# A change to a kernel

A Trainium2 kernel in Tile. Each change is traced through the code before it is run; then its result is given, and at the end why.

## The inputs

From the reference program:

~~~python
kernel_name = 'mk_decoder_postln_d1_seqx_r4_0f63d9'
~~~

The reference program's inputs, by name, type and shape:

~~~text
x: float32 [4, 512, 512]
ctx_1024: float32 [4, 512, 256]
L0_attn_Wq: float32 [512, 512]
L0_attn_Wk: float32 [512, 512]
L0_attn_Wv: float32 [512, 512]
L0_attn_Wo: float32 [512, 512]
L0_attn_rms_w: float32 [512]
L0_xattn_in_proj_w: float32 [512, 256]
L0_xattn_conv_w: float32 [512, 1, 4]
L0_xattn_conv_b: float32 [512]
L0_xattn_x_proj_w: float32 [48, 512]
L0_xattn_dt_proj_w: float32 [512, 16]
L0_xattn_dt_proj_b: float32 [512]
L0_xattn_A_log: float32 [512, 16]
L0_xattn_D: float32 [512]
L0_ffn_router_weight: float32 [64, 512]
L0_ffn_gate_up_proj: float32 [64, 512, 384]
L0_ffn_down_proj: float32 [64, 192, 512]
~~~

## The kernel

This version passes the check below. Parts that the changes do not touch are left out, as marked.

~~~python
from contextlib import ExitStack
import concourse.bass as bass
import concourse.tile as tile
from concourse import mybir
from concourse.bass import IndirectOffsetOnAxis
from concourse._compat import with_exitstack
F32 = mybir.dt.float32
F32R = mybir.dt.float32r
BF16 = mybir.dt.bfloat16
I32 = mybir.dt.int32
AF = mybir.ActivationFunctionType
ALU = mybir.AluOpType
PSUM = bass.MemoryType.PSUM
DRAM = bass.MemoryType.DRAM
B, T, E = 4, 512, 512
H, D = 16, 32
P = 128
NT = T // P
NK = E // P
DM = 256
NS = 16
NE = 64
CAP = 256
NTOK = B * T
FI = 192
ROWS = NTOK + CAP
XW = E + NE
# ... lines 28 to 38 stand in the diff
@with_exitstack
def kernel_body(ctx: ExitStack, tc: tile.TileContext, i: dict, out: bass.AP):
    nc = tc.nc
    def pool(name, bufs=1, space=None, stack=ctx):
        if space is None:
            return stack.enter_context(tc.tile_pool(name=name, bufs=bufs))
        return stack.enter_context(tc.tile_pool(name=name, bufs=bufs, space=space))
    dram = pool("dram", 1, DRAM)
    cp = pool("const")
    xext = dram.tile([ROWS, XW], F32, name="xext")
    ya = dram.tile([ROWS, E], F32, name="ya")
    slot_ids = dram.tile([NSLOT, 1], I32, name="slot_ids")
    ident = cp.tile([P, P], F32, name="ident")
    nc.sync.dma_start(ident, i["c_ident"])
    ph1 = ExitStack()
# ... lines 54 to 68 stand in the diff
def unordered(tc, writes, x):
    for w in writes[1:]:
        tc.declare_no_dep(x.ins, w.ins, reason="rows differ")
    after(tc, x, writes[0])
# ... lines 73 to 83 stand in the diff
    w1 = pool("w1", 1, stack=st)
    sb = pool("sb1", 1, stack=st)
    ps = pool("ps1", 1, PSUM, stack=st)
    dram = pool("dram1", 1, DRAM, stack=st)
    xdram = dram.tile([B, NS, T], F32, name="xdram")
    def mm(name):
        return ps.tile([P, 512], F32, tag="mm", name=name, bufs=2)
    def ma(name):
        return ps.tile([P, 512], F32, tag="ma", name=name, bufs=1)
    turnn = [0]
    def mp(name, first=False):
        turnn[0] += 1
        if first and turnn[0] % 3:
            return ps.tile([P, 512], F32, tag="st", name=name, bufs=2)
        return ps.tile([P, 512], F32, tag="mp", name=name, bufs=1)
    ctxs = {}
    def load_ctx(b):
        for h in range(2):
            c = sb.tile([P, NT, P], F32, tag="ctx", name="ctx", bufs=CTXB)
            nc.sync.dma_start(c, i["ctx_1024"][b, :, h * P : (h + 1) * P].rearrange("(t p) e -> p t e", p=P))
            ctxs[b, h] = c
    def mf(name):
        return ps.tile([P, 512], F32, tag="mf", name=name, bufs=1)
# ... lines 107 to 110 left out
    def wsplit(name, src):
        hi = w1.tile([P, NK, E], F32R, name=name + "h")
        lo = w1.tile([P, NK, E], F32R, name=name + "l")
        for k in range(0, NK, 2):
            raw = sb.tile([P, NK, SEG], F32, tag="db", name="raw", bufs=RING)
            raw = raw.rearrange("p k l -> p (k l)")[:, 0 : 2 * E].rearrange("p (k e) -> p k e", k=2)
            nc.sync.dma_start(raw, src[:, k : k + 2, :])
            nc.scalar.copy(hi[:, k : k + 2, :], raw)
            nc.gpsimd.tensor_tensor(lo[:, k : k + 2, :], raw, hi[:, k : k + 2, :].bitcast(F32), ALU.subtract)
        return hi, lo
    eps = w1.tile([P, 1], F32, name="eps")
    nc.vector.memset(eps, 1e-5)
    l1pb = w1.tile([P, 1], F32, name="l1pb")
    nc.vector.memset(l1pb, L1P[1])
    l1pt = w1.tile([P, 1], F32, name="l1pt")
    nc.vector.memset(l1pt, 200.0)
    ones1 = w1.tile([P, 1], F32, name="ones1")
    nc.vector.memset(ones1, 1.0)
    winT = w1.tile([P, 2, E], F32, name="winT")
    xpT = w1.tile([P, NK, 48], F32, name="xpT")
    rtT = w1.tile([P, NK, NE], F32, name="rtT")
    dtwS = w1.tile([80, E], F32R, name="dtwS")
    dtS = w1.tile([80, T], F32R, name="dtS")
    nc.gpsimd.memset(dtwS.bitcast(F32), 0.0)
    nc.gpsimd.memset(dtS.bitcast(F32), 0.0)
    def layernorm(dst, src, tmp, ssum, tag):
# ... lines 137 to 161 stand in the diff
        def proj(dst, w):
            n = 0
            for xj, wj in ((xh, w[0]), (xh, w[1]), (xl, w[0])):
# ... lines 165 to 174 stand in the diff
            pr = pq4[:, :, :, 0:8]
            m2 = sb.tile([P, H, 2, 8], F32, tag="m2", name="m2", bufs=1)
            cb = cosT[:, t : t + 1, :].rearrange("p o (j d) -> p o j d", j=2).to_broadcast([P, H, 2, 8])
# ... lines 178 to 188 stand in the diff
        qr, kr = rot
# ... lines 190 to 195 stand in the diff
        if t > 0:
            qTd = sb.tile([P, E], F32, tag="qTd", name="qTd", bufs=2)
            nc.vector.tensor_tensor(qTd, pt, qdec.rearrange("p g c -> p (g c)"), ALU.mult)
        yield
# ... lines 200 to 205 stand in the diff
            k3 = kr.rearrange("p (h d) -> p h d", h=H)
            nc.gpsimd.tensor_tensor(k3, k3, kdec.rearrange("p (h o) -> p h o", o=1).to_broadcast([P, H, 32]), ALU.mult)
        qkvs[b, t] = (qT, qTd, kT, kr, v)
        yield
    def attn_b(b, t):
# ... lines 211 to 239 stand in the diff
                kv = sb.tile([P, NK, P], F32, tag="kv", name="kv", bufs=1)
                nc.vector.tensor_tensor(kv, pk3, bdb, ALU.mult)
                kvs[b] = kv
            else:
                nkv = sb.tile([P, E], F32, tag="sm", name="nkv", bufs=2).rearrange("p (g c) -> p g c", g=NK)
# ... lines 245 to 268 stand in the diff
    def prep(b):
        ctxT = sb.tile([P, 2, T], F32, tag="ctxT", name="ctxT", bufs=1)
        if b > 0:
            load_ctx(b)
        for h in range(2):
            c = ctxs.pop((b, h))
# ... lines 275 to 310 stand in the diff
        yield
    halves = {}
    def prep_half(b, h):
        u = us[b]
        cols = slice(h * HL, (h + 1) * HL)
        dt = sb.tile([P, NK, HL], F32, tag="dt", name="dt", bufs=2)
        dtu = sb.tile([P, NK, HL], F32, tag="dtu", name="dtu", bufs=2)
        for k in range(0, NK, 2):
# ... lines 319 to 325 stand in the diff
        for t in (2 * h, 2 * h + 1):
# ... lines 327 to 335 stand in the diff
            if t % 2:
                halves[b, h] = (dt, dtu, acc)
            yield
    def softplus(dst, src, k):
        ax = sb.tile([P, 2, HL], F32, tag="ax", name="ax", bufs=1)
        e = sb.tile([P, 2, HL], F32, tag="e", name="e", bufs=1)
        pl = sb.tile([P, 2, HL], F32, tag="pl", name="pl", bufs=1)
        mk = sb.tile([P, 2, HL], mybir.dt.uint8, tag="mk", name="mk", bufs=1)
# ... lines 344 to 363 stand in the diff
    convw = wtile("convw", [P, NK, 4], i["L0_xattn_conv_w"].rearrange("(k p) o w -> p k (o w)", p=P), nc.scalar)
    convb = wtile("convb", [P, NK], i["L0_xattn_conv_b"].rearrange("(k p) -> p k", p=P))
    xpw = sb.tile([48, E], F32, tag="qT", name="xpw", bufs=2)
    nc.scalar.dma_start(xpw, i["L0_xattn_x_proj_w"])
    dtw = sb.tile([P, NK, 16], F32, tag="kT", name="dtw", bufs=2)
    nc.sync.dma_start(dtw, i["L0_xattn_dt_proj_w"].rearrange("(k p) n -> p k n", p=P))
    dtb = wtile("dtb", [P, NK], i["L0_xattn_dt_proj_b"].rearrange("(k p) -> p k", p=P), nc.scalar)
    aA = wtile("aA", [P, NK, NS], i["L0_xattn_A_log"].rearrange("(k p) n -> p k n", p=P))
    dD = wtile("dD", [P, NK], i["L0_xattn_D"].rearrange("(k p) -> p k", p=P), nc.scalar)
    for h in range(2):
        pt = mm("pt_win")
        for k in range(NK):
            nc.tensor.transpose(pt[:, k * P : (k + 1) * P], win[:, k, h * P : (h + 1) * P], ident)
        nc.scalar.copy(winT[:, h, :], pt)
    pt = mm("pt_xp")
    for k in range(NK):
        nc.tensor.transpose(pt[:, k * 48 : (k + 1) * 48], xpw[:, k * P : (k + 1) * P], ident[:48, :48])
    nc.scalar.copy(xpT.rearrange("p k n -> p (k n)"), pt[:, 0 : NK * 48])
    pt = mm("pt_dt")
    for k in range(NK):
        nc.tensor.transpose(pt[0:16, k * P : (k + 1) * P], dtw[:, k, :], ident)
    nc.scalar.copy(dtwS[0:16, :], pt[0:16, :])
    nc.vector.tensor_tensor(dtwS[64:80, :], pt[0:16, :], dtwS[0:16, :].bitcast(F32), ALU.subtract)
# ... lines 387 to 392 stand in the diff
    wk = wsplit("wk", i["L0_attn_Wk"].rearrange("(k p) n -> p k n", p=P))
    wv = wsplit("wv", i["L0_attn_Wv"].rearrange("(k p) n -> p k n", p=P))
    dmT = wtile("dmT", [P, H, P], i["c_dmT"])
    qdec = wtile("qdec", [P, NK, P], i["c_qdec"], nc.scalar)
    kdec = wtile("kdec", [P, H], i["c_kdec"], nc.scalar)
    rck = wtile("rck", [P, NK], i["c_rck"], nc.scalar)
    bdm = wtile("bdm", [P, P], i["c_bd"], nc.scalar)
    wo = wtile("wo", [P, NK, E], i["L0_attn_Wo"].rearrange("(k p) n -> p k n", p=P))
    rw = wtile("rw", [P, NK], i["L0_attn_rms_w"].rearrange("(k p) -> p k", p=P), nc.scalar)
    rt = sb.tile([NE, E], F32, tag="aT", name="rt", bufs=1)
    nc.scalar.dma_start(rt, i["L0_ffn_router_weight"])
    drain(prep(0))
    drain(prep_half(0, 0))
    for k in range(NK):
        nc.vector.tensor_scalar(wo[:, k, :], wo[:, k, :], rw[:, k : k + 1], None, ALU.mult)
    pt = mm("pt_rt")
    for k in range(NK):
        nc.tensor.transpose(pt[:, k * NE : (k + 1) * NE], rt[:, k * P : (k + 1) * P], ident[:NE, :NE])
    nc.scalar.copy(rtT.rearrange("p k n -> p (k n)"), pt[:, 0 : NK * NE])
    tri = w1.tile([P, P], BF16, name="tri")
    nc.gpsimd.dma_start(tri, i["c_tri"])
    onesb = w1.tile([P, P], BF16, name="onesb")
    nc.vector.memset(onesb, 1.0)
    ecol = wtile("ecol", [P, NE], i["c_ecol"])
    tokid = w1.tile([P, B * NT], I32, name="tokid")
    nc.gpsimd.iota(tokid, [[P, B * NT]], base=0, channel_multiplier=1)
    cnt = w1.tile([P, NE], BF16, name="cnt")
    nc.vector.memset(cnt, 0.0)
    ids0 = sb.tile([P, 2 * NE], I32, tag="sz", name="ids0", bufs=2)
    nc.gpsimd.iota(ids0, [[0, NE], [P, 2]], base=NTOK, channel_multiplier=1)
    slot_writes = [nc.sync.dma_start(slot_ids[:].rearrange("(p c) o -> p (c o)", p=P), ids0)]
    zero = sb.tile([P, E], F32, tag="sz", name="zero", bufs=2)
    nc.vector.memset(zero, 0.0)
    for r in range(CAP // P):
        rs = slice(NTOK + r * P, NTOK + (r + 1) * P)
        nc.sync.dma_start(xext[rs, 0:E], zero)
        nc.sync.dma_start(xext[rs, E:XW], zero[:, 0:NE])
        nc.sync.dma_start(ya[rs, :], zero)
    das = []
    for j in range(2):
        da = w1.tile([P, NK, SEG], F32, name=f"da{j}")
        nc.gpsimd.memset(da, 0.0)
# ... lines 435 to 477 stand in the diff
            x2, sz = acc[t - 2 * h], szs[t - 2 * h]
# ... lines 479 to 499 stand in the diff
            return sb.tile([P, NE], dt, tag="r_" + name, name="r_" + name, bufs=1)
        lg = s64("lg")
# ... lines 502 to 524 stand in the diff
        hi = lg
        nc.vector.tensor_scalar(hi, pos, 128.0, 1.0 - 128.0 * 128.0, ALU.is_ge, ALU.mult)
        ok = s64("ok")
        nc.vector.scalar_tensor_tensor(ok, pos, float(CAP), sel, ALU.is_lt, ALU.mult)
        nc.vector.scalar_tensor_tensor(hi, pos, 128.0, hi, ALU.mult, ALU.add)
        nc.vector.tensor_tensor(hi, ecol, hi, ALU.subtract)
        nc.vector.tensor_tensor(hi, hi, ok, ALU.mult)
        v8 = sb.tile([P, 8], F32, tag="v8", name="v8", bufs=1)
        nc.vector.max(v8, hi)
        rows = sb.tile([P, 8], I32, tag="rows", name="rows", bufs=3)
# ... lines 535 to 559 stand in the diff
            if b > 0:
                yield from prep(b)
                yield from prep_half(b, 0)
            yield from prep_half(b, 1)
    at = attn_all()
# ... lines 565 to 590 stand in the diff
    ps = pool("ps2", 1, PSUM, stack=st)
    ids = sb.tile([P, 2 * NE], I32, name="ids")
    ld = nc.sync.dma_start(ids, slot_ids[:].rearrange("(p c) o -> p (c o)", p=P))
    for w in slot_writes:
        after(tc, ld, w)
    gup = i["L0_ffn_gate_up_proj"]
    dwn = i["L0_ffn_down_proj"]
    NC2 = CAP // P
    raw, wts, rows, xts, pss, hs, outs, adds = {}, {}, {}, {}, {}, {}, {}, {}
    def load(e):
        wg = sb.tile([P, NK, 2 * FI], F32, tag="wg", name="wg", bufs=3)
        nc.sync.dma_start(wg, gup[e].rearrange("(k p) f -> p k f", p=P))
        wd = sb.tile([P, 2, E], F32, tag="wd", name="wd", bufs=3)
        nc.sync.dma_start(wd[:, 0, :], dwn[e, 0:P, :])
        nc.sync.dma_start(wd[0:64, 1, :], dwn[e, P:FI, :])
        raw[e] = (wg, wd)
    def gather(e, c):
        x = sb.tile([P, XW], F32, tag="xg", name="xg", bufs=8)
        nc.gpsimd.indirect_dma_start(
            out=x[:], out_offset=None, in_=xext[:],
            in_offset=IndirectOffsetOnAxis(ap=ids[:, 2 * e + c : 2 * e + c + 1], axis=0))
        rows[e, c] = x
    def wsplit(e, part):
# ... lines 614 to 622 left out
        if part in (0, 1):
            ks = slice(2 * part, 2 * part + 2)
            src = wgv[:, ks, :, 0:P]
            nc.scalar.copy(gh[:, ks, 0:2, :], src)
            nc.vector.tensor_tensor(gl[:, ks, 0:2, :], src, gh[:, ks, 0:2, :].bitcast(F32), ALU.subtract)
        elif part == 2:
            src = wgv[:, :, :, P:FI]
            h_ = gh[:, :, 2, :].rearrange("p k (j f) -> p k j f", j=2)
            nc.scalar.copy(h_, src)
            nc.vector.tensor_tensor(gl[:, :, 2, :].rearrange("p k (j f) -> p k j f", j=2), src, h_.bitcast(F32), ALU.subtract)
        elif part == 3:
            nc.scalar.copy(dh[:, 0, :], wd[:, 0, :])
            nc.vector.tensor_tensor(dl[:, 0, :], wd[:, 0, :], dh[:, 0, :].bitcast(F32), ALU.subtract)
        else:
            nc.scalar.copy(dh[0:64, 1, :], wd[0:64, 1, :])
            nc.vector.tensor_copy(dh[64:128, 1, :], wd[0:64, 1, :])
            nc.vector.tensor_tensor(dl[0:64, 1, :], wd[0:64, 1, :], dh[0:64, 1, :].bitcast(F32), ALU.subtract)
    def turn(e):
        pt = []
        for k in range(NK):
            if k % 2 == 0:
                pt.append(ps.tile([P, 2, CAP], F32, tag="pt", name="pt", bufs=2))
            for c in range(NC2):
                nc.tensor.transpose(pt[-1][:, k % 2, c * P : (c + 1) * P], rows[e, c][:, k * P : (k + 1) * P], ident)
        xts[e] = pt
    def xsplit(e):
        pt = xts[e]
        xh = sb.tile([P, NK, CAP], F32R, tag="xh", name="xh", bufs=2)
        xl = sb.tile([P, NK, CAP], F32R, tag="xl", name="xl", bufs=2)
        for k in range(0, NK, 2):
            nc.scalar.copy(xh[:, k : k + 2, :], pt[k // 2])
            nc.vector.tensor_tensor(xl[:, k : k + 2, :], pt[k // 2], xh[:, k : k + 2, :].bitcast(F32), ALU.subtract)
        xts[e] = (xh, xl)
    def up(e, j):
        gh, gl = wts[e][0:2]
        xh, xl = xts[e]
        if j == 0:
            pg = ps.tile([P, 2, CAP], F32, tag="pg", name="pg", bufs=2)
            pm = ps.tile([P, 512], F32, tag="pm", name="pm", bufs=2)
            pss[e] = (pg, pm)
        pg, pm = pss[e]
        dst = (pg[:, 0, :], pg[:, 1, :], pm[:, 0:CAP])[j]
        n = 0
        for wj, xj in ((gh, xh), (gl, xh), (gh, xl)):
            for k in range(NK):
                nc.tensor.matmul(dst, wj[:, k, j, :], xj[:, k, :], start=(n == 0), stop=(n == 3 * NK - 1))
                n += 1
    def act0(e):
        pg, pm = pss[e]
# ... lines 672 to 674 left out
        nc.vector.tensor_tensor(h0, pg[:, 1, :], s0, ALU.mult)
        hs[e] = [h0]
    def act1(e):
        pg, pm = pss[e]
# ... lines 679 to 681 left out
        nc.vector.tensor_tensor(h1[0:64, :], pm[64:128, 0:CAP], s1[64:128, :], ALU.mult)
        hs[e].append(h1)
    def hsplit0(e):
        h0 = hs[e][0]
        h0h = sb.tile([P, CAP], F32R, tag="h0h", name="h0h", bufs=2)
        h0l = sb.tile([P, CAP], F32R, tag="h0l", name="h0l", bufs=2)
        nc.scalar.copy(h0h, h0)
        nc.vector.tensor_tensor(h0l, h0, h0h.bitcast(F32), ALU.subtract)
        hs[e] = [h0h, h0l]
    def hsplit1(e):
        h1 = hs[e].pop()
        h1s = sb.tile([P, CAP], F32R, tag="h1s", name="h1s", bufs=2)
        nc.scalar.copy(h1s[0:64, :], h1[0:64, :])
        nc.vector.tensor_tensor(h1s[64:128, :], h1[0:64, :], h1s[0:64, :].bitcast(F32), ALU.subtract)
        hs[e].append(h1s)
    def down(e, c):
        dh, dl = wts[e][2:4]
        h0h, h0l, h1s = hs[e]
        cs = slice(c * P, (c + 1) * P)
        po = ps.tile([P, E], F32, tag="po", name="po", bufs=2)
# ... lines 702 to 707 left out
    def scatter(e, c):
        yo = sb.tile([P, E], F32, tag="yo", name="yo", bufs=6)
        nc.scalar.activation(yo, outs.pop((e, c)), AF.Copy, scale=rows.pop((e, c))[:, E + e : E + e + 1])
        w = nc.gpsimd.indirect_dma_start(
            out=ya[:], out_offset=IndirectOffsetOnAxis(ap=ids[:, 2 * e + c : 2 * e + c + 1], axis=0),
            in_=yo[:], in_offset=None, compute_op=ALU.add, bounds_check=ROWS - 1, oob_is_err=True)
        adds[e, c] = w
        if e > 0:
            if c == 1:
                tc.declare_no_dep(w.ins, adds[e, 0].ins, reason="rows differ")
            for cc in range(NC2):
                after(tc, w, adds[e - 1, cc])
    steps = ((load, 4), (gather, 3, 0), (gather, 3, 1), (up, 0, 0), (wsplit, 1, 0), (up, 0, 1), (act0, 0), (wsplit, 1, 1),
             (turn, 1), (hsplit0, 0), (xsplit, 1), (up, 0, 2), (wsplit, 1, 2), (act1, 0), (down, -1, 0), (wsplit, 1, 3), (hsplit1, 0),
             (scatter, -1, 0), (down, -1, 1), (wsplit, 1, 4), (scatter, -1, 1))
    with tc.manual_schedule():
        for j in range(-4, NE + 1):
            for f, d, *args in steps:
                if 0 <= j + d < NE:
                    f(j + d, *args)
    eps = sb.tile([P, 1], F32, name="eps2")
    nc.vector.memset(eps, 1e-5)
    tc.keep_in_program_order(nc.scalar.preload_act_table_set("natural_log_exp_and_others"))
    G = 4
    yv = ya[0:NTOK, :].rearrange("(g c p) d -> g p c d", p=P, c=G)
    ov = out.rearrange("b t d -> (b t) d").rearrange("(g c p) d -> g p c d", p=P, c=G)
    fin = []
    for g in range(NTOK // (G * P)):
        a = sb.tile([P, G, E], F32, tag="fa", name="fa", bufs=4)
        ld = (nc.sync, nc.scalar)[g % 2].dma_start(a, yv[g])
        for c in range(NC2):
            after(tc, ld, adds[NE - 1, c])
        fin.append(a)
    for g, a in enumerate(fin):
        mv = sb.tile([P, G, 2], F32, tag="mv", name="mv", bufs=2)
        for c in range(G):
            st6 = sb.tile([P, 6], F32, tag="st6", name="st6", bufs=4)
# ... lines 745 to 751 stand in the diff
        for c in range(G):
            if c % 2:
                nc.vector.tensor_scalar(o[:, c, :], a[:, c, :], mv[:, c, 0:1], r[:, c : c + 1], ALU.subtract, ALU.mult)
            else:
                nc.scalar.activation(o[:, c, :], a[:, c, :], AF.Identity, bias=nb[:, c : c + 1], scale=r[:, c : c + 1])
        (nc.sync, nc.scalar)[g % 2].dma_start(ov[g], o)
_INS = ["x", "ctx_1024", "L0_attn_Wq", "L0_attn_Wk", "L0_attn_Wv", "L0_attn_Wo", "L0_attn_rms_w",
        "L0_xattn_in_proj_w", "L0_xattn_conv_w", "L0_xattn_conv_b", "L0_xattn_x_proj_w", "L0_xattn_dt_proj_w",
        "L0_xattn_dt_proj_b", "L0_xattn_A_log", "L0_xattn_D", "L0_ffn_router_weight", "L0_ffn_gate_up_proj",
        "L0_ffn_down_proj"]
_OUTS = [((4, 512, 512), "float32")]
def _consts():
    import numpy as np
    f = np.float32
    freq = (f(1.0 / 1024.0) ** np.linspace(0.0, 1.0, 8, dtype=f)).astype(f)
    theta = np.arange(T, dtype=f)[:, None] * freq[None, :]
    cos = np.cos(theta.astype(f)).astype(f)
    sin = np.sin(theta.astype(f)).astype(f)
    ct = np.concatenate([cos, cos], 1).reshape(NT, P, 16).transpose(1, 0, 2)
    sn = np.concatenate([-sin, sin], 1).reshape(NT, P, 16).transpose(1, 0, 2)
    start = 2.0 ** (-2.0 ** (-(4 - 3)))
    slopes = np.array([start * start**k for k in range(H)], dtype=f)
    r = np.exp(-slopes).astype(f).astype(np.float64)
    c = np.arange(P)
# ... lines 776 to 778 left out
    dmT = np.where(diff[None] >= 0, r[:, None, None] ** np.maximum(diff, 0)[None], 0.0).astype(f)
    bd = (c[:, None] // 32 == c[None, :] // 32).astype(f)
    rC = (r ** 128.0).astype(f)
    rck = np.stack([np.repeat(rC[4 * g : 4 * g + 4], 32) for g in range(NK)], 1).astype(f)
    q4 = np.stack([np.repeat(qdec[4 * g : 4 * g + 4], 32, axis=0) for g in range(NK)], 1)
    return {
        "c_ident": np.eye(P, dtype=f),
        "c_cos": ct, "c_sin": sn,
        "c_qdec": q4, "c_kdec": kdec.T, "c_rck": rck, "c_bd": bd,
        "c_dmT": dmT.reshape(NK, 4, P, P).transpose(1, 0, 2, 3).reshape(H, P, P).transpose(1, 0, 2),
        "c_tri": (c[:, None] < c[None, :]).astype(f),
        "c_ecol": np.broadcast_to((BIG - 2.0 * np.arange(NE)).astype(f)[None, :], (P, NE)),
    }
def _build(nc, inputs):
    import numpy as np
    arrays, aps = {}, {}
    consts = _consts()
    for name in _INS + list(consts):
        a = np.ascontiguousarray(consts[name] if name in consts else inputs[name])
        arrays[f"in_{name}_dram"] = a
        aps[name] = nc.dram_tensor(f"in_{name}_dram", a.shape, mybir.dt.from_np(a.dtype), kind="ExternalInput").ap()
    outs = [nc.dram_tensor(f"out_{j}_dram", s, mybir.dt.from_np(np.dtype(d)), kind="ExternalOutput").ap()
# ... lines 801 to 804 left out
def kernel(**inputs):
    import concourse.bacc as bacc
    from concourse.bass_utils import run_bass_kernel_spmd
# ... lines 808 to 811 left out
~~~

## The check

Each version is built for the chip and then run in the instruction-level simulator with its race detector on. The run must end, and the outputs must be finite and agree with the reference within bounds. A version can fail by a data race, a semaphore race, a deadlock, NaN or inf, wrong values, a read of memory that it has not written, or a refusal by the build. The simulator fills memory that was never written with NaN and refuses most reads of bytes that still belong to an earlier tile. Tile gives a tile its slot at its first write; tiles of one tag take their slots in the order in which the code first writes them, while other ready work may be reordered; a deadlock over slots is found when the kernel is built.

## Change 1, to the kernel above

~~~diff
--- before.py
+++ after.py
@@ -28,11 +28,13 @@
 NSLOT = NE * CAP
 BIG = 32768.0
 L1P = (0.5709343914455971, -0.437830540460525, 0.8083043568124023)
-LEAD = 6
-YA = (24,) + (12,) * 7
-YP = (7, 7)
-RATE_F = 0.4
-F0 = 0
+LEAD = 36
+YA = (45,) + (36,) * 7
+YP = (25, 25)
+HOPA, HOPB = 18, 15
+SLOTS = 2 * B * NS
+RATE_F = (2.0, 3.0)
+FS = (2, 6)
 RING = 3
 CTXB = 1
 SCAT = 1
@@ -54,15 +56,20 @@
     slot_writes = mixer_body(tc, nc, i, pool, ph1, cp, ident, xext, ya, slot_ids)
     ph1.close()
     ffn_body(tc, nc, i, pool, ctx, cp, ident, xext, ya, slot_ids, out, slot_writes)
-def rsqrt_into(nc, pl, dst, var, eps, tag, n=1.0):
+def rsqrt_steps(nc, pl, dst, var, eps, tag, n=1.0):
     w = dst.shape[-1]
     v = pl.tile([P, 2, w], F32, tag=tag + "v", name=tag + "v", bufs=2)
     y, q = v[:, 0, :], v[:, 1, :]
     nc.scalar.activation(y, var, AF.Ln, bias=eps, scale=1.0 / n)
     nc.scalar.activation(y, y, AF.Exp, scale=-0.5)
+    yield
     nc.vector.scalar_tensor_tensor(q, var, n * 1e-5, y, ALU.add, ALU.mult)
     nc.vector.scalar_tensor_tensor(q, q, -0.5 / n, y, ALU.mult, ALU.mult)
     nc.vector.scalar_tensor_tensor(dst, q, 1.5, y, ALU.add, ALU.mult)
+def drain(g, n=10**9):
+    for _ in range(n):
+        if next(g, "end") == "end":
+            return
 def after(tc, a, b, sync=True):
     kind = mybir.DependencyClass.Sync if sync else mybir.DependencyClass.NoSync
     tc.add_manual_dep(a.ins, b.ins.name, mybir.DependencyInfo(kind, mybir.DependencyReason.DATA), reason="order")
@@ -73,11 +80,8 @@
     writes.append(x)
 def silu(tc, nc, *args):
     xs = [nc.scalar.activation(dst, src, AF.Silu) for dst, src in args]
-    with tc.high_priority():
-        y = nc.scalar.preload_act_table_set("natural_log_exp_and_others")
-    for x in xs:
-        after(tc, y, x, sync=False)
-    return y
+    y = nc.scalar.preload_act_table_set("natural_log_exp_and_others")
+    return xs, y
 HL = T // 2
 SEG = HL + 1
 def mixer_body(tc, nc, i, pool, st, cp, ident, xext, ya, slot_ids):
@@ -137,25 +141,27 @@
         ssq = sb.tile([P, 1], F32, tag=tag + "q", name="ssq", bufs=2)
         nc.scalar.activation(tmp, src, AF.Square, bias=ssum, scale=-float(E), accum_out=ssq)
         rs = sb.tile([P, 2], F32, tag=tag + "r", name="lnr", bufs=2)
-        rsqrt_into(nc, sb, rs[:, 0:1], ssq, eps, tag, float(E) ** 3)
+        yield from rsqrt_steps(nc, sb, rs[:, 0:1], ssq, eps, tag, float(E) ** 3)
         nc.vector.tensor_scalar(rs[:, 1:2], ssum, -1.0 / E, rs[:, 0:1], ALU.mult, ALU.mult)
+        yield
         nc.scalar.activation(dst, src, AF.Identity, bias=rs[:, 1:2], scale=rs[:, 0:1])
     def load_x(b, t):
         xt = sb.tile([P, E], F32, tag="xt", name="xt", bufs=2)
         nc.sync.dma_start(xt, i["x"][b, t * P : (t + 1) * P, :])
         xts[b, t] = xt
     x1s = {}
+    nextx = {}
     kvs = {}
     qkvs = {}
     def attn_a(b, t):
-        if (b, t) not in xts:
-            load_x(b, t)
         xt = xts[b, t]
         pt = ma("pt_x")
         for k in range(NK):
             nc.tensor.transpose(pt[:, k * P : (k + 1) * P], xt[:, k * P : (k + 1) * P], ident)
+        yield
         xh = sb.tile([P, E], F32R, tag="xh", name="xh", bufs=1)
         nc.scalar.copy(xh, pt)
+        yield
         xl = sb.tile([P, E], F32R, tag="xl", name="xl", bufs=1)
         nc.vector.tensor_tensor(xl, pt, xh.bitcast(F32), ALU.subtract)
         yield
@@ -165,10 +171,13 @@
                 for k in range(NK):
                     nc.tensor.matmul(dst, xj[:, k * P : (k + 1) * P], wj[:, k, :], start=(n == 0), stop=(n == 3 * NK - 1))
                     n += 1
+                    if n == 6:
+                        yield
+            yield
         rot = []
         for name, w in (("q", wq), ("k", wk)):
             pq = ma("p" + name)
-            proj(pq, w)
+            yield from proj(pq, w)
             r = sb.tile([P, H, 2, 16], F32, tag=name + "r", name=name + "r", bufs=1 + (name == "k"))
             pq4 = pq.rearrange("p (h j d) -> p h j d", h=H, j=2)
             nc.scalar.copy(r[:, :, :, 8:16], pq4[:, :, :, 8:16])
@@ -178,11 +187,11 @@
             sn = sinT[:, t : t + 1, :].rearrange("p o (j d) -> p o j d", j=2).to_broadcast([P, H, 2, 8])
             nc.vector.tensor_tensor(r[:, :, :, 0:8], pr, cb, ALU.mult)
             nc.vector.tensor_tensor(m2, pr, sn, ALU.mult)
+            yield
             nc.gpsimd.tensor_tensor(r[:, :, :, 0:8], r[:, :, :, 0:8], m2[:, :, ::-1, :], ALU.add)
             rot.append(r.rearrange("p h j d -> p (h j d)"))
-            yield
         pv = ma("pv")
-        proj(pv, wv)
+        yield from proj(pv, wv)
         v = sb.tile([P, E], F32, tag="v", name="v", bufs=2)
         nc.scalar.copy(v, pv)
         yield
@@ -190,6 +199,7 @@
         pt = ma("pt_q")
         for k in range(NK):
             nc.tensor.transpose(pt[:, k * P : (k + 1) * P], qr[:, k * P : (k + 1) * P], ident)
+        yield
         qT = sb.tile([P, E], F32, tag="qT", name="qT", bufs=2)
         nc.scalar.copy(qT, pt)
         qTd = None
@@ -200,6 +210,7 @@
         pt = ma("pt_k")
         for k in range(NK):
             nc.tensor.transpose(pt[:, k * P : (k + 1) * P], kr[:, k * P : (k + 1) * P], ident)
+        yield
         kT = sb.tile([P, E], F32, tag="kT", name="kT", bufs=2)
         nc.scalar.copy(kT, pt)
         if t < NT - 1:
@@ -211,29 +222,49 @@
         kv = kvs.get(b)
         qT, qTd, kT, kd, v = qkvs.pop((b, t))
         pa = ps.tile([P, 512], F32, tag="pa", name="pa", bufs=1)
-        if t > 0:
-            for g in range(NK):
-                gs = slice(g * P, (g + 1) * P)
-                nc.tensor.matmul(pa[:, gs], kv[:, g, :], qTd[:, gs], start=(g == 0), stop=False, skip_group_check=True)
-        for hh in range(4):
+        def scores(hh):
             hs = slice(hh * 32, hh * 32 + 32)
             sc = mm("sc")
             for g in range(NK):
                 gs = slice(g * P, (g + 1) * P)
                 nc.tensor.matmul(sc[:, gs], kT[hs, gs], qT[hs, gs], start=True, stop=True, tile_position=(hh * 32, 0))
+            return sc
+        def decay(hh, sc):
             sm = sb.tile([P, 512], F32, tag="sm", name="sm", bufs=2)
             nc.vector.tensor_tensor(sm, sc, dmT[:, 4 * hh : 4 * hh + 4, :].rearrange("p h c -> p (h c)"), ALU.mult)
+            return sm
+        def intra(hh, sm):
+            hs = slice(hh * 32, hh * 32 + 32)
             for g in range(NK):
                 gs = slice(g * P, (g + 1) * P)
                 h = 4 * g + hh
                 nc.tensor.matmul(pa[hs, gs], v[:, h * 32 : h * 32 + 32], sm[:, gs],
                                  start=(t == 0 and g == 0), stop=True, skip_group_check=True, tile_position=(0, hh * 32))
-            yield
+        scs, sms = {}, {}
+        for hh in range(6):
+            if hh == 0 and t > 0:
+                for g in range(NK):
+                    gs = slice(g * P, (g + 1) * P)
+                    nc.tensor.matmul(pa[:, gs], kv[:, g, :], qTd[:, gs], start=(g == 0), stop=False, skip_group_check=True)
+            if hh >= 2:
+                intra(hh - 2, sms.pop(hh - 2))
+            if 1 <= hh <= 4:
+                sms[hh - 1] = decay(hh - 1, scs.pop(hh - 1))
+            if hh < 4:
+                scs[hh] = scores(hh)
+            if hh < 5:
+                yield
         if t < NT - 1:
             pk = mm("pk")
             for g in range(NK):
                 gs = slice(g * P, (g + 1) * P)
                 nc.tensor.matmul(pk[:, gs], kd[:, gs], v[:, gs], start=True, stop=True)
+        yield
+        sq = sb.tile([P, E], F32, tag="sm", name="sq", bufs=2)
+        nc.scalar.activation(sq, pa, AF.Square)
+        aT = sb.tile([P, E], F32, tag="aT", name="aT", bufs=1)
+        nc.scalar.copy(aT, pa)
+        if t < NT - 1:
             bdb = bdm.rearrange("p (o c) -> p o c", o=1).to_broadcast([P, NK, P])
             pk3 = pk.rearrange("p (g c) -> p g c", g=NK)
             if t == 0:
@@ -245,24 +276,29 @@
                 nc.vector.tensor_tensor(nkv, pk3, bdb, ALU.mult)
                 nc.gpsimd.tensor_tensor(kv, kv, rck.rearrange("p (g o) -> p g o", o=1).to_broadcast([P, NK, P]), ALU.mult)
                 nc.gpsimd.tensor_tensor(kv, kv, nkv, ALU.add)
-        sq = sb.tile([P, E], F32, tag="sm", name="sq", bufs=2)
-        nc.scalar.activation(sq, pa, AF.Square)
-        aT = sb.tile([P, E], F32, tag="aT", name="aT", bufs=1)
-        nc.scalar.copy(aT, pa)
+        yield
         pss = mm("pss")
         for g in range(NK):
             nc.tensor.matmul(pss[:, 0:1], sq[:, g * P : (g + 1) * P], ones1, start=(g == 0), stop=(g == NK - 1))
+        yield
         rstd = sb.tile([P, 1], F32, tag="rstd", name="rstd", bufs=2)
-        rsqrt_into(nc, sb, rstd, pss[:, 0:1], eps, "rs", float(E))
-        yield
+        rg = rsqrt_steps(nc, sb, rstd, pss[:, 0:1], eps, "rs", float(E))
+        drain(rg, 1)
         po = mm("po")
         for k in range(NK):
             nc.tensor.matmul(po, aT[:, k * P : (k + 1) * P], wo[:, k, :], start=(k == 0), stop=(k == NK - 1))
+            if k == 1:
+                yield
+        drain(rg)
+        yield
         xr = xts.pop((b, t))
+        if (b, t) in nextx:
+            load_x(*nextx[b, t])
         xsum = sb.tile([P, 1], F32, tag="xsum", name="xsum", bufs=2)
         nc.vector.scalar_tensor_tensor(xr, po, rstd, xr, ALU.mult, ALU.add, accum_out=xsum)
+        yield
         x1 = sb.tile([P, E], F32, tag="x1", name="x1", bufs=6)
-        layernorm(x1, xr, x1, xsum, "a")
+        yield from layernorm(x1, xr, x1, xsum, "a")
         x1s[b, t] = x1
         yield
     us, cTs = {}, {}
@@ -275,36 +311,45 @@
             pt = mp("pt_c", b == 0)
             for t in range(NT):
                 nc.tensor.transpose(pt[:, t * P : (t + 1) * P], c[:, t, :], ident)
+            yield
             nc.scalar.copy(ctxT[:, h, :], pt)
-        yield
+            yield
         u = sb.tile([P, NK, T], F32, tag="u", name="u", bufs=1)
         for k in range(NK):
             px = mp("px", b == 0)
             for h in range(2):
                 nc.tensor.matmul(px, winT[:, h, k * P : (k + 1) * P], ctxT[:, h, :], start=(h == 0), stop=(h == 1))
+            yield
             cv = u[:, k, :]
             nc.scalar.activation(cv, px, AF.Identity, bias=convb[:, k : k + 1], scale=convw[:, k, 3:4])
+            yield
             for s in range(1, 4):
                 nc.vector.scalar_tensor_tensor(cv[:, s:], px[:, : T - s], convw[:, k, 3 - s : 4 - s], cv[:, s:], ALU.mult, ALU.add)
             yield
         if b == 0:
-            y = silu(tc, nc, *((u[:, k, :], u[:, k, :]) for k in range(NK)))
+            xs, y = silu(tc, nc, *((u[:, k, :], u[:, k, :]) for k in range(NK)))
+            for x in xs:
+                after(tc, y, x, sync=False)
             after(tc, nc.scalar.activation(aA, aA, AF.Exp), y, sync=False)
             nc.vector.tensor_scalar(aA, aA, -1.0, None, ALU.mult)
         else:
             silu(tc, nc, (u.rearrange("p k l -> p (k l)"), u.rearrange("p k l -> p (k l)")))
+        yield
         pxd = mp("pxd", b == 0)
         for k in range(NK):
             nc.tensor.matmul(pxd[0:48, :], xpT[:, k, :], u[:, k, :], start=(k == 0), stop=(k == NK - 1))
+        yield
         xd = sb.tile([P, NT, P], F32, tag="ctx", name="xd", bufs=CTXB)[0:48].rearrange("p t e -> p (t e)")
         nc.scalar.copy(xd, pxd[0:48, :])
         nc.scalar.copy(dtS[0:16, :], xd[0:16, :])
         nc.scalar.copy(dtS[64:80, :], xd[0:16, :])
         nc.vector.tensor_tensor(dtS[32:48, :], xd[0:16, :], dtS[0:16, :].bitcast(F32), ALU.subtract)
         nc.sync.dma_start(xdram[b], xd[16:32, :])
+        yield
         pct = mp("pct", b == 0)
         for t in range(NT):
             nc.tensor.transpose(pct[:, t * 16 : (t + 1) * 16], xd[32:48, t * P : (t + 1) * P], ident[32:48, 32:48])
+        yield
         cT = sb.tile([P, NT, NS], F32, tag="cT", name="cT", bufs=2)
         nc.scalar.copy(cT.rearrange("p t n -> p (t n)"), pct[:, 0 : NT * NS])
         us[b], cTs[b] = u, cT
@@ -319,7 +364,8 @@
             pd = mp("pd", (b, h) == (0, 0))
             for kk in (k, k + 1):
                 nc.tensor.matmul(pd[:, (kk - k) * HL : (kk - k + 1) * HL], dtwS[:, kk * P : (kk + 1) * P], dtS[:, cols], start=True, stop=True)
-            softplus(dt[:, k : k + 2, :], pd.rearrange("p (k l) -> p k l", k=2), k)
+            yield
+            yield from softplus(dt[:, k : k + 2, :], pd.rearrange("p (k l) -> p k l", k=2), k)
             nc.vector.tensor_tensor(dtu[:, k : k + 2, :], dt[:, k : k + 2, :], u[:, k : k + 2, cols], ALU.mult)
             yield
         acc = []
@@ -327,9 +373,11 @@
             ud = sb.tile([P, 2, HL], F32, tag="e", name="ud", bufs=1).rearrange("p k l -> p (k l)").rearrange("p (k l) -> p k l", k=NK)
             for k in range(NK):
                 nc.scalar.mul(ud[:, k, :], u[:, k, t * P : (t + 1) * P], dD[:, k : k + 1])
+            yield
             pu = mp("pu")
             for k in range(NK):
                 nc.tensor.transpose(pu[:, k * P : (k + 1) * P], ud[:, k, :], ident)
+            yield
             a = sb.tile([P, E], F32, tag="acc", name="acc", bufs=5)
             nc.scalar.copy(a, pu)
             acc.append(a)
@@ -344,20 +392,15 @@
         for j in range(2):
             nc.scalar.activation(dst[:, j, :], src[:, j, :], AF.Relu, bias=dtb[:, k + j : k + j + 1])
             nc.scalar.activation(ax[:, j, :], src[:, j, :], AF.Abs, bias=dtb[:, k + j : k + j + 1])
+        yield
         nc.scalar.activation(e, ax, AF.Exp, scale=-1.0)
         nc.scalar.activation(ax, e, AF.Ln, bias=1.0)
         nc.scalar.activation(pl, e, AF.Square, scale=L1P[0], bias=l1pb)
         nc.scalar.activation(mk, e, AF.Relu, scale=-1e4, bias=l1pt)
+        yield
         nc.vector.scalar_tensor_tensor(pl, pl, L1P[2], e, ALU.add, ALU.mult)
         nc.vector.copy_predicated(ax, mk, pl)
         nc.vector.tensor_tensor(dst, ax, dst, ALU.add)
-    def drain(g, n=10**9):
-        for _ in range(n):
-            if next(g, "end") == "end":
-                return
-    def chain(*gs):
-        for g in gs:
-            yield from g
     load_ctx(0)
     win = sb.tile([P, NK, DM], F32, tag="u", name="win", bufs=1)
     nc.scalar.dma_start(win, i["L0_xattn_in_proj_w"].rearrange("(k p) n -> p k n", p=P))
@@ -387,6 +430,7 @@
     nc.scalar.copy(dtwS[32:48, :], pt[0:16, :])
     xts = {}
     load_x(0, 0)
+    load_x(0, 1)
     wq = wsplit("wq", i["L0_attn_Wq"].rearrange("(k p) n -> p k n", p=P))
     cosT = wtile("cosT", [P, NT, 16], i["c_cos"], nc.scalar)
     sinT = wtile("sinT", [P, NT, 16], i["c_sin"], nc.scalar)
@@ -435,43 +479,66 @@
         das.append(da)
     carry = w1.tile([P, NS, NK], F32, name="carry")
     bbs = {}
-    def scan_step(b, h, n):
-        dt, dtu, acc = halves[b, h]
-        cT = cTs[b]
-        if n % 2 == 0:
+    dbs = {}
+    def scan_bb(m):
+        s, n = divmod(m, NS)
+        b, h = divmod(s, 2)
+        if n % 2 == 0 and m < SLOTS:
             bb = sb.tile([P, 2, HL], F32, tag="bb", name="bb", bufs=2)
             nc.sync.dma_start(bb, xdram[b, n : n + 2, h * HL : (h + 1) * HL].rearrange("(o n) l -> o n l", o=1).to_broadcast([P, 2, HL]))
-            bbs[0] = bb
-        da = das[n % 2]
-        for k in range(NK):
-            nc.scalar.activation(da[:, k, 1:SEG], dt[:, k, :], AF.Exp, scale=aA[:, k, n : n + 1])
+            bbs[m // 2] = bb
+    def scan_mul(m):
+        s, n = divmod(m, NS)
+        b, h = divmod(s, 2)
+        dt, dtu, _ = halves[b, h]
         db = sb.tile([P, NK, SEG], F32, tag="db", name="db", bufs=RING)
+        dbs[m] = db
         if h == 0:
             nc.gpsimd.memset(db[:, :, 0], 0.0)
         else:
-            nc.scalar.copy(db[:, :, 0], carry[:, n, :])
-        mul = nc.gpsimd.tensor_tensor(db[:, :, 1:SEG], dtu, bbs[0][:, n % 2 : n % 2 + 1, :].to_broadcast([P, NK, HL]), ALU.mult)
-        s = db
-        nc.vector.tensor_tensor_scan(s.rearrange("p k l -> p (k l)"), da.rearrange("p k l -> p (k l)"),
-                                     db.rearrange("p k l -> p (k l)"), 0.0, ALU.mult, ALU.add)
-        if h == 0:
-            nc.scalar.copy(carry[:, n, :], s[:, :, HL])
-        for j in range(2):
-            pst = ps.tile([P, 512], F32, tag="st", name="pst", bufs=2)
-            for k in range(NK):
-                nc.tensor.transpose(pst[:, k * P : (k + 1) * P], s[:, k, 1 + j * P : 1 + (j + 1) * P], ident)
-            nc.vector.scalar_tensor_tensor(acc[j], pst, cT[:, 2 * h + j, n : n + 1], acc[j], ALU.mult, ALU.add)
-        return mul
+            nc.gpsimd.tensor_copy(db[:, :, 0], carry[:, n, :])
+        nc.gpsimd.tensor_tensor(db[:, :, 1:SEG], dtu, bbs[m // 2][:, n % 2 : n % 2 + 1, :].to_broadcast([P, NK, HL]), ALU.mult)
+    def scan_exp(m, ks):
+        s, n = divmod(m, NS)
+        dt = halves[divmod(s, 2)][0]
+        for k in ks:
+            nc.scalar.activation(das[n % 2][:, k, 1:SEG], dt[:, k, :], AF.Exp, scale=aA[:, k, n : n + 1])
+    def scan_run(m):
+        n, h = m % NS, m // NS % 2
+        db = dbs[m]
+        flat = db.rearrange("p k l -> p (k l)")
+        nc.vector.tensor_tensor_scan(flat, das[n % 2].rearrange("p k l -> p (k l)"), flat, 0.0, ALU.mult, ALU.add)
+    psts = {}
+    def scan_turn(m, j):
+        s = dbs[m]
+        if j == 0 and m // NS % 2 == 0:
+            nc.gpsimd.tensor_copy(carry[:, m % NS, :], s[:, :, HL])
+        pst = ps.tile([P, 512], F32, tag="st", name="pst", bufs=2)
+        for k in range(NK):
+            nc.tensor.transpose(pst[:, k * P : (k + 1) * P], s[:, k, 1 + j * P : 1 + (j + 1) * P], ident)
+        psts[m, j] = pst
+        if j == 1:
+            del dbs[m]
+    def scan_sum(m, j):
+        s, n = divmod(m, NS)
+        b, h = divmod(s, 2)
+        acc = halves[b, h][2]
+        nc.vector.scalar_tensor_tensor(acc[j], psts.pop((m, j)), cTs[b][:, 2 * h + j, n : n + 1], acc[j], ALU.mult, ALU.add)
     def finish(b, h):
         acc = halves[b, h][2]
         szs, pzs = [], []
         for t in (2 * h, 2 * h + 1):
-            pz = mp("pz") if t % 2 else mf("pz")
+            pz = mf("pz")
             for k in range(NK):
                 nc.tensor.transpose(pz[:, k * P : (k + 1) * P], x1s[b, k][:, t * P : (t + 1) * P], ident)
             sz = sb.tile([P, E], F32, tag="sz", name="sz", bufs=2)
             szs.append(sz)
+            yield
+            if t % 2 == 0:
+                nc.scalar.copy(sz, pz)
+                pz = sz
             pzs.append(pz)
+            yield
         silu(tc, nc, *zip(szs, pzs))
         yield
         for t in (2 * h, 2 * h + 1):
@@ -479,21 +546,25 @@
             nc.vector.tensor_tensor(x2, x2, sz, ALU.mult)
             xsum = sb.tile([P, 1], F32, tag="xsum2", name="xsum2", bufs=2)
             nc.vector.scalar_tensor_tensor(x2, x2, 1.0, x1s[b, t], ALU.mult, ALU.add, accum_out=xsum)
-            layernorm(x2, x2, sz, xsum, "b")
-            yield
+            yield
+            yield from layernorm(x2, x2, sz, xsum, "b")
+            yield
+            r0 = b * T + t * P
+            nc.sync.dma_start(xext[r0 : r0 + P, 0:E], x2)
+            nc.sync.dma_start(ya[r0 : r0 + P, :], x2)
             pt = mf("pt_2")
             for k in range(NK):
                 nc.tensor.transpose(pt[:, k * P : (k + 1) * P], x2[:, k * P : (k + 1) * P], ident)
+            yield
             nc.scalar.copy(sz, pt)
+            yield
             plg = mf("plg")
             for k in range(NK):
                 nc.tensor.matmul(plg[:, 0:NE], sz[:, k * P : (k + 1) * P], rtT[:, k, :], start=(k == 0), stop=(k == NK - 1))
+            yield
             wt = sb.tile([P, NE], F32, tag="wt", name="wt", bufs=2)
-            route(b, t, plg, wt)
-            r0 = b * T + t * P
-            nc.sync.dma_start(xext[r0 : r0 + P, 0:E], x2)
+            yield from route(b, t, plg, wt)
             nc.sync.dma_start(xext[r0 : r0 + P, E:XW], wt)
-            nc.sync.dma_start(ya[r0 : r0 + P, :], x2)
             yield
     def route(b, t, plg, wt):
         def s64(name, dt=F32):
@@ -502,23 +573,26 @@
         nc.vector.tensor_copy(lg, plg[:, 0:NE])
         m8 = sb.tile([P, 8], F32, tag="m8", name="m8", bufs=1)
         nc.vector.max(m8, lg)
+        nm = sb.tile([P, 1], F32, tag="nm", name="nm", bufs=1)
+        nc.vector.tensor_scalar(nm, m8[:, 0:1], -1.0, None, ALU.mult)
         rp = s64("rp")
         nc.vector.match_replace(rp, m8, lg, -3.0e38)
         sel = s64("sel", BF16)
         nc.vector.tensor_tensor(sel, lg, rp, ALU.not_equal)
-        nm = sb.tile([P, 1], F32, tag="nm", name="nm", bufs=1)
-        nc.vector.tensor_scalar(nm, m8[:, 0:1], -1.0, None, ALU.mult)
+        yield
         ex = s64("ex")
         se = sb.tile([P, 2], F32, tag="se", name="se", bufs=1)
         nc.scalar.activation(ex, lg, AF.Exp, bias=nm, accum_out=se[:, 0:1])
+        pp = plg[:, NE : 2 * NE]
+        nc.tensor.matmul(pp, tri, sel, start=True, stop=False)
+        nc.tensor.matmul(pp, onesb, cnt, start=False, stop=True)
+        yield
         rs = sb.tile([P, 2], F32, tag="rsm", name="rsm", bufs=1)
         nc.vector.reciprocal(rs[:, 0:1], se[:, 0:1])
         nc.vector.scalar_tensor_tensor(ex, ex, rs[:, 0:1], sel, ALU.mult, ALU.mult, accum_out=se[:, 1:2])
         nc.vector.reciprocal(rs[:, 1:2], se[:, 1:2])
         nc.vector.tensor_scalar(wt, ex, rs[:, 1:2], None, ALU.mult)
-        pp = plg[:, NE : 2 * NE]
-        nc.tensor.matmul(pp, tri, sel, start=True, stop=False)
-        nc.tensor.matmul(pp, onesb, cnt, start=False, stop=True)
+        yield
         nc.vector.tensor_tensor(cnt, cnt, sel, ALU.add)
         pos = rp
         nc.vector.tensor_copy(pos, pp)
@@ -535,25 +609,28 @@
         nc.vector.tensor_scalar(rows, v8, -1.0, BIG, ALU.mult, ALU.add)
         scats.extend((rows, b * NT + t, k) for k in range(8))
     scats = []
-    def scatter(n, behind=None):
+    def scatter(n):
         for rows, j, k in scats[:n]:
             w = nc.gpsimd.indirect_dma_start(
                 out=slot_ids[:], out_offset=IndirectOffsetOnAxis(ap=rows[:, k : k + 1], axis=0),
                 in_=tokid[:, j : j + 1], in_offset=None, bounds_check=NSLOT - 1, oob_is_err=False)
             unordered(tc, slot_writes, w)
-            if behind is not None:
-                after(tc, w, behind, sync=False)
         del scats[:n]
+    tiles = [(b, t) for b in range(B) for t in range(NT)]
+    nextx.update(zip(tiles, tiles[2:]))
     def attn_all():
-        tiles = [(b, t) for b in range(B) for t in range(NT)]
         yield from attn_a(*tiles[0])
         for j, bt in enumerate(tiles):
             gb = attn_b(*bt)
             ga = attn_a(*tiles[j + 1]) if j + 1 < len(tiles) else iter(())
-            for _ in range(6):
-                drain(gb, 1)
+            nb = 0
+            for n in range(HOPA):
                 drain(ga, 1)
+                while nb < (n + 1) * HOPB / HOPA:
+                    drain(gb, 1)
+                    nb += 1
                 yield
+            drain(ga)
             drain(gb)
     def prep_all():
         for b in range(B):
@@ -565,26 +642,57 @@
     pr = prep_all()
     fin = iter(())
     drain(at, LEAD)
-    for s in range(2 * B):
-        b, h = divmod(s, 2)
-        if s > 0:
-            fin = finish(*divmod(s - 1, 2))
-        na, nf, np = 0, 0, 0
-        for n in range(NS):
-            scatter(SCAT, scan_step(b, h, n))
-            while na < YA[s] * (n + 1) / NS:
-                drain(at, 1)
-                na += 1
-            while nf < RATE_F * (n + 1 - F0):
-                drain(fin, 1)
-                nf += 1
-            while np < YP[h] * (n + 1) / NS:
-                drain(pr, 1)
-                np += 1
+    cn = [0, 0]
+    with tc.manual_schedule():
+        scan_bb(0)
+        scan_mul(0)
+        scan_exp(0, range(NK))
+        for m in range(SLOTS + 1):
+            s, n = divmod(m, NS)
+            h = s % 2
+            nf = 0
+            if n == FS[h] and 0 < s:
+                drain(fin)
+                fin = finish(*divmod(s - 1, 2))
+                nfin = 0
+            def others(frac):
+                if m == SLOTS:
+                    return
+                x = (n + frac) / NS
+                while cn[0] < sum(YA[:s]) + YA[s] * x:
+                    drain(at, 1)
+                    cn[0] += 1
+                while cn[1] < sum(YP[i % 2] for i in range(s)) + YP[h] * x:
+                    drain(pr, 1)
+                    cn[1] += 1
+            if m % 2 == 0:
+                scan_bb(m + 2)
+            if m < SLOTS:
+                scan_run(m)
+            if m > 0:
+                scan_turn(m - 1, 0)
+                scan_turn(m - 1, 1)
+            if m + 1 < SLOTS:
+                scan_mul(m + 1)
+                scatter(SCAT)
+                scan_exp(m + 1, (0, 1))
+            others(0.33)
+            if m > 0:
+                scan_sum(m - 1, 0)
+            others(0.5)
+            if m > 0:
+                scan_sum(m - 1, 1)
+            if s > 0 and n >= FS[h]:
+                while nfin < RATE_F[h] * (n - FS[h] + 1):
+                    drain(fin, 1)
+                    nfin += 1
+            if m + 1 < SLOTS:
+                scan_exp(m + 1, (2, 3))
+            others(1.0)
+        drain(at)
         drain(fin)
-    drain(at)
-    drain(finish(B - 1, 1))
-    scatter(len(scats))
+        drain(finish(B - 1, 1))
+        scatter(len(scats))
     return slot_writes
 def ffn_body(tc, nc, i, pool, st, cp, ident, xext, ya, slot_ids, out, slot_writes):
     sb = pool("sb2", 1, stack=st)
@@ -745,7 +853,7 @@
             nc.vector.bn_stats(st6, a[:, c, :])
             nc.vector.bn_aggr(mv[:, c, :], st6)
         r = sb.tile([P, G], F32, tag="lnr", name="lnr", bufs=2)
-        rsqrt_into(nc, sb, r, mv[:, :, 1], eps, "ln")
+        drain(rsqrt_steps(nc, sb, r, mv[:, :, 1], eps, "ln"))
         nb = sb.tile([P, G], F32, tag="lnb", name="lnb", bufs=2)
         nc.vector.scalar_tensor_tensor(nb, mv[:, :, 0], -1.0, r, ALU.mult, ALU.mult)
         o = sb.tile([P, G, E], F32, tag="fo", name="fo", bufs=2)
~~~

### Trace

1. Hunks in order.
- Constants: LEAD 36, YA (45, 36×7), YP (25, 25), HOPA/HOPB 18/15, SLOTS 128, RATE_F (2, 3), FS (2, 6).
- `rsqrt_steps` becomes a generator and `drain` moves to module level.
- `silu` loses `high_priority` and its edges, kept only for `b == 0`.
- `layernorm`, `attn_a`, `proj`: yields added; `load_x` leaves `attn_a` (tag xt, 2 slots).
- `attn_b`: scores/decay/intra pipelined (mm 2, sm 2, pa); sq/aT move up; `load_x(*nextx)` added.
- `prep`, `prep_half`, `softplus`: yields added (mp, u, dt, dtu, acc 5).
- `load_x(0, 1)` added.
- `scan_step` splits into bb/mul/exp/run/turn/sum (bb 2, db 3, st 2); carry copies move to GpSimd.
- `finish`: both pz on mf, the even one copied to sz; x2 stores move earlier.
- `route`: reordered. `scatter` loses `behind` (rows 3).
- Driver loop rewritten inside `tc.manual_schedule()`; ffn drains `rsqrt_steps`.

2. Yield counts.
- `attn_a`: 3 + 3 + 3 + 3 + 4 = 16, within HOPA 18.
- `attn_b`: 5 + 6 + 2 + 1 = 14, within HOPB 15.
- `prep`: 4 + 12 + 5 = 21.
- `prep_half`: 2×4 + 2×3 = 14.
- `finish`: 5 + 2×11 = 27.
- `pr` spends 14 steps on batch 0 and 49 on each later batch, while YP grants 50 per batch. So `pr` gains one step per batch on the scan.

3. Does every dictionary entry exist when read?
- `halves[1,0]` is set at pr step 14+21+14 = 49. `scan_mul(32)` runs at m=31, after `others(1.0)` of m=30: 25+25×15/16 = 48.4, so 49 steps. Met exactly. Batch 2 needs 98 and has 99.
- `x1s[0,3]` is set at at-step 16+54+16 = 86. `finish(0,0)` first runs at m=22, with 36+60 = 96 steps done.
- `xts` of tile j+2 is loaded at step 11 of `attn_b` j, one round before its `attn_a`.
- `nfin` is set at `n == FS[h]` before use.
No lookup fails.

4. Scan rings.
- At iteration m, db of m−1, m and m+1 are live: 3 = RING.
- Both `pst` tiles are summed in the same iteration: 2 slots.
- `scan_bb(m+2)` at even m takes the slot last read by `scan_mul(m-1)` at iteration m−2.
- `carry[:, 15, :]` is written at m=16 and read at m=30; column 0 at m=1 and m=15.
- `xdram[1]` is stored at pr step 33; `scan_bb(32)` comes at m=30.
- The new GpSimd copies touch only db and carry, both SBUF.

5. PSUM. Tags mm 2, ma, st 2, mp, mf, pa make 8 banks. In `attn_b`, `decay(hh-1)` pops its sc before `scores(hh)`. pk is read out before `po`; pss and po then fill mm. In `finish`, `nc.scalar.copy(sz, pz)` frees mf before the second `mf("pz")`, and `silu` frees it before `pt_2`. `pp` shares plg's tile, and its `start=True` follows the read `tensor_copy(lg, plg[:, 0:NE])`, so the logits are already out.

6. dt and x1 slots.
- dt of (3,1) is first written at pr step 147+2 = 149. That needs 125+25x > 148, so n+frac > 14.72: `others(1.0)` of m=94. `scan_exp(95, (2, 3))`, the last reader of dt (2,1), stands just above it. Tight but ordered.
- x1 of tile 6 is written at at-step 138 (s=2, n=8). `finish(0,1)` last reads `x1s[0,0]` at its step 3 (n=3). The pattern repeats every 72 steps without drift.

7. acc slots (`bufs=5`). Number the tiles: (0,0) 0,1; (0,1) 2,3; on to (3,1) 14,15. The second tile of (b,1) needs the first tile of (b−1,1) released, since the four between are live. For tile 15 those are 11, 12, 13 and 14.
When is that first tile released? In `finish`: step 5 silu, 6 gate and residual, 7 Square/Ln/Exp, 8 vector part, 9 `nc.scalar.activation(dst, src, AF.Identity, ...)` on x2, 10 the two stores and the `pt_2` transposes. With FS 2 and rate 2, nfin is 8 after n=5 and 10 after n=6. That drain stands after `others(0.5)`.
When is `nc.scalar.copy(a, pu)` traced?
- b=1: step 63, 50+25x > 62, n+frac > 7.68. After n=6.
- b=2: step 112, 100+25x > 111, n+frac > 7.04. After n=6.
- b=3: step 161, 150+25x > 160, n+frac > 6.4. `others(0.5)` at n=6 gives 160.16, so cn[1] reaches 161 there, at m=102.
At m=102 the copy into tile 15 is traced before steps 9 and 10 of `finish(2,1)`.

8. Is that a cycle? The copy is on ScalarE and needs a slot. Tile 10 is released only after its Identity activation, also on ScalarE and traced later. Tile 11 comes later still in `finish(2,1)`, through ScalarE layernorm work. Tiles 12 and 13 wait for `finish(3,0)`, and tile 14 for `finish(3,1)`. The Trainium skill, page "PSUM — Partial Sum Buffer", states that the ScalarE queue is strict FIFO. With the copy placed ahead of the activation, neither proceeds. The definition of `manual_schedule` is not printed. The printed code treats it as keeping traced order: `silu` keeps its `after` edges only for the `b == 0` call outside the block, and `scatter` drops `behind`. Under that order the cycle forms on every run.

9. The first tile of (3,1), tile 14 at step 158, takes tile 9's slot. `finish(2,0)` gets 30 steps in s=5 against 27 needed, so it is free. Tile 13 at step 147 (n≈13 of s=5) needs tile 8, released at n=9.

10. Other slot requests traced ahead of their release.
- `load_x(*nextx[b, t])` precedes the readers of `xr`, with both xt slots live. The sync queue waits for steps 11 to 14 of `attn_b`, about 1.3 iterations. A `bb` load behind it feeds `scan_run` two iterations later, after those steps. No cycle follows along that path, but the margin is small, and the `finish` stores also queue behind the load.
- rows (`bufs=3`): `finish(3,0)` makes tiles at m=123 and 126. Only three scatters follow (m=124 to 126). `finish(3,1)` adds two more, so four tiles precede `scatter(len(scats))`. The fourth write is on VectorE and the releasing scatters are on GpSimd, needing only the first tile. This is a possible stall at most, and later than m=102.

11. Values. The moved x2 stores follow the final layernorm write. `matmul(pp, onesb, cnt)` still precedes the `cnt` update. `silu(sz, sz)` reads bytes that the copy wrote. `drain(rg)` completes `rstd` before its use.

12. Weighing. Lookups, rings, PSUM and values close. The acc tag runs out at m=102 because `pr` drifts one step per batch, and the release sits behind the waiting copy on ScalarE. That holds on every schedule that keeps traced order, and it ranks above the possible xt and rows stalls, which are of the same kind. A pass would require the manual block to move the copy back. The forecast is a slot deadlock found when the kernel is built.

Verdict before the run: it deadlocks (chance of passing: 14 in 100).

### Result

The version deadlocked.

~~~text
DeadlockException: Deadlock detected!
Tile acc_6717 (needed by I-6718, InstTensorCopy from kernel.py::382) is waiting for a slot of tag 'acc' (without tag= or offset=, a tile's tag is its name) of pool 'sb1' (bufs=5); all of that tag's slots are held by acc_4700, acc_4841, acc_6039, acc_6156, acc_6591.
If the tiles on a line above must be live at the same time, raise bufs= for their tag or give some of them another tag.
  line 917, in kernel: arrays = _build(nc, inputs)
  line 910, in _build: with tile.TileContext(nc) as tc:
~~~

## Trying a fix

Steps 7 and 8 found this: `acc_6717` is tile 15, needed by I-6718, `nc.scalar.copy(a, pu)`; the five listed holders, `acc_4700` to `acc_6591`, are tiles 10 to 14. `finish(2, 1)` must advance sooner. Step 10's rows tail is also mended.

~~~diff
--- before.py
+++ after.py
@@ -34,5 +34,5 @@
 HOPA, HOPB = 18, 15
 SLOTS = 2 * B * NS
-RATE_F = (2.0, 3.0)
+RATE_F = (3.0, 3.0)
 FS = (2, 6)
 RING = 3
@@ -692,4 +692,5 @@
         drain(at)
         drain(fin)
+        scatter(len(scats))
         drain(finish(B - 1, 1))
         scatter(len(scats))
~~~

At rate 3 `finish(2, 1)` reaches step 12 after n=5, so tile 10's last reads in step 10 precede the copy at n=6. No memory is added, and `pr` keeps its exact lookup margin. Rows tiles come at n=7 and n=10 with their predecessors' scatters already traced; the early flush covers the tail. The second x2 stores now queue behind a blocked `load_x` at n=8, but no acc copy waits for them there. A fault after m=102 remains possible. Chance of passing: 77 in 100.

The patched version passed the check.

The run confirms that the patch cures the `acc` deadlock: the faster `finish` releases the slot ahead of the copy, with no memory added. The patched version was not run on a chip. It gives up some of the spread of `finish` over the half. The early `scatter` was not tested alone, so neither its need nor its effect is proven. `YP` still grants 50 steps where `pr` uses 49. Cutting the two halves evenly to 49 in all would not do by itself: step 3 needs pr step 49 by `others(1.0)` of m=30, and 24.5+24.5×15/16 is 47.5, which gives only 48 steps, so `halves[1,0]` would be missing when `scan_mul(32)` reads it.

## Why change 1 failed

In a block that keeps traced order, a copy that waits for a slot must not stand ahead of the same engine's work on which the release depends. The strict FIFO ScalarE queue comes from the Trainium skill, "PSUM — Partial Sum Buffer"; the slot count comes from the message. That the block keeps traced order is inferred from the dropped edges, and the deadlock agrees with it.

In the earlier passing kernel `pr` needed and received 14 steps per batch, the release at n=5 preceded the copy at n=6, and the mixer was not manually scheduled.

On a chip. The build stops while the instructions are being ordered, so no program exists and nothing reaches a chip.

The trace in hindsight. Steps 7 and 8 decided it, and their counts hold.

Step 8 rested on the unprinted definition of `manual_schedule`; the deadlock on `acc` agrees with traced order being kept on each engine.

Of step 10's two doubts, the patched version does not test the rows stall, since it flushes the scatters before the last `finish`. The xt doubt is settled for this check: the patched version leaves those slots and `load_x` as they were, and it passed.

To carry over. When generators are interleaved at fixed rates inside a manual schedule, compare each generator's steps per batch with the steps granted, and run the last batch by hand. In such a block, for each tag, check that a tile's first write is not traced ahead of a same-engine instruction on which the release of its slot depends, directly or through work on other engines.
